# A change to a kernel

A Trainium2 kernel in raw Bass. Each change is traced through the code before it is run; then its result is given, and at the end why.

## The inputs

From the reference program:

~~~python
kernel_name = 'mk_cond_seq_d2_seqx_r4_b43e31'
~~~

The reference program's inputs, by name, type and shape:

~~~text
x: float32 [32, 256, 256]
cond_1024: float32 [32, 256]
L0_cond_w_norm1: float32 [256]
L0_cond_t1_w1: float32 [256, 256]
L0_cond_t1_b1: float32 [256]
L0_cond_t1_w2: float32 [256, 512]
L0_cond_t1_b2: float32 [512]
L0_cond_w_norm2: float32 [256]
L0_cond_t2_w1: float32 [256, 256]
L0_cond_t2_b1: float32 [256]
L0_cond_t2_w2: float32 [256, 512]
L0_cond_t2_b2: float32 [512]
L0_cond_wq: float32 [256, 256]
L0_cond_bq: float32 [256]
L0_cond_wk: float32 [256, 256]
L0_cond_bk: float32 [256]
L0_cond_wv: float32 [256, 256]
L0_cond_bv: float32 [256]
L0_cond_wo: float32 [256, 256]
L0_cond_bo: float32 [256]
L0_cond_w_gate: float32 [256, 1024]
L0_cond_w_up: float32 [256, 1024]
L0_cond_w_down: float32 [1024, 256]
L1_cond_ln_g: float32 [256]
L1_cond_ln_b: float32 [256]
L1_cond_Wg: float32 [256, 256]
L1_cond_bg: float32 [256]
L1_cond_Wb: float32 [256, 256]
L1_cond_bb: float32 [256]
L1_cond_Wqkv: float32 [768, 256]
L1_cond_bqkv: float32 [768]
L1_cond_Wp: float32 [256, 256]
L1_cond_bp: float32 [256]
L1_cond_W1: float32 [1024, 256]
L1_cond_b1: float32 [1024]
L1_cond_W2: float32 [256, 1024]
L1_cond_b2: float32 [256]
~~~

## The kernel

This version passes the check below. Parts that the changes do not touch are left out, as marked.

~~~python
from contextlib import ExitStack
import numpy as np
import concourse.bass as bass
from concourse import mybir
ALU = mybir.AluOpType
ACT = mybir.ActivationFunctionType
AX_X = mybir.AxisListType.X
F32 = mybir.dt.float32
F32R = mybir.dt.float32r
P = 128
B = 32
S = 256
# ... lines 13 to 25 left out
RING = 3
FIRST_LOOPED, LAST_LOOPED = 3, 30
LAST_ITERATION = B + 2
# ... lines 29 to 51 left out
class Events:
    def __init__(self, sem, layer):
        self.x_loaded = sem(f"x_loaded{layer}")
        self.res_loaded = sem(f"res_loaded{layer}")
        self.stored = sem(f"stored{layer}")
# ... lines 57 to 76 left out
        self.turnedA = sem(f"turnedA{layer}")
        self.affineA = sem(f"affineA{layer}")
        self.highA = sem(f"highA{layer}")
        self.lowA = sem(f"lowA{layer}")
# ... lines 81 to 92 left out
        if layer == 0:
# ... lines 94 to 97 left out
            self.lowB = sem(f"lowB{layer}")
# ... lines 99 to 104 left out
            self.multed = sem(f"multed{layer}")
# ... lines 106 to 109 left out
            self.ffn_added1 = sem(f"ffn_added1{layer}")
# ... lines 111 to 116 left out
def build_program(nc, x, w_all, w_small, vecs, condT, rows, tables, out):
    mid = nc.dram_tensor("mid", (B, S, D), F32, kind="Internal").ap()
    gs_rows = nc.dram_tensor("gs_rows", (B, 2 * D), F32, kind="Internal").ap()
    with ExitStack() as ctx:
# ... lines 121 to 126 left out
        with nc.sbuf_tensor("stacks01", [P, RING - 1, SLOTS, 2, S], F32), \
             nc.sbuf_tensor("stage12", [P, 2, WCOLS], F32) as stage12:
            pass
        stack = sb("stack", [P, RING, SLOTS, 2, S], F32R)
# ... lines 131 to 137 left out
        val = sb("val", [P, RING, TT, H, HD + 1])
# ... lines 139 to 207 left out
        ev = [Events(sem, 0), Events(sem, 1)]
# ... lines 209 to 222 left out
        def ring_uses(L):
            n = ev[L]
            if L == 0:
                uses = [("out", -2, n.res_added, 1, 1), ("d0", -3, n.ffn_added0, 1, 1), ("q0", 1, n.qk_biased, 4, 2),
                        ("q1", 1, n.qk_biased, 4, 4), ("TB", -2, n.affineB, 2, 2), ("d1", -3, n.ffn_added1, 1, 1),
                        ("mA", 0, n.m_taken, 2, 1), ("V", 1, n.v_taken, 1, 1),
                        ("G0", -2, n.gelued, 4, 1), ("U0", -2, n.multed, 4, 1), ("mB", 0, n.m_taken, 2, 2),
                        ("G1", -2, n.gelued, 4, 2), ("o0", -1, n.o_normed, 2, 1), ("o1", -1, n.o_normed, 2, 2),
                        ("U1", -2, n.multed, 4, 2), ("TA", 2, n.affineA, 2, 2), ("G2", -2, n.gelued, 4, 3), ("U2", -2, n.multed, 4, 3),
                        ("oT", -1, n.a_low, 1, 1), ("G3", -2, n.gelued, 4, 4), ("U3", -2, n.multed, 4, 4)]
            else:
                uses = [("o0", -2, n.o_normed, 2, 1), ("o1", -2, n.o_normed, 2, 2), ("q0", 1, n.qk_biased, 4, 2),
                        ("oT", -2, n.a_low, 1, 1), ("q1", 1, n.qk_biased, 4, 4), ("out", -2, n.res_added, 1, 1),
                        ("mA", 0, n.m_taken, 2, 1), ("TA", 2, n.affineA, 2, 2), ("V", 1, n.v_taken, 1, 1),
# ... lines 237 to 250 left out
        def wait_dense(eng, L, i, name):
            if is_last_ffn(L, i, name):
                k = LAST_FFN.index(name)
                if k >= 2:
                    wait(eng, (ev[0].multed if k % 2 else ev[0].gelued), B - 1, PAIRS, k // 2)
# ... lines 256 to 259 left out
            for back in range(1, 2 * n):
                k = u - 3 * back
                it, slot = k // n, k % n
                _, off, s, per, c = uses[slot]
# ... lines 264 to 271 left out
        def peeled(step, first, last):
            for i in range(first, last):
                step(i, i % RING)
        def looped(eng, step):
            with eng.Fori(FIRST_LOOPED, LAST_LOOPED - RING + 1, RING) as r:
                for j in range(RING):
                    step(r + j, (FIRST_LOOPED + j) % RING)
        block = ctx.enter_context(nc.Block())
        @block.tensor
        def _(pe):
# ... lines 282 to 312 left out
            def layer(L):
                n = ev[L]
# ... lines 315 to 363 left out
                def project_qk(i, m, b, t, q):
                    o = dense(L, i, m, f"q{t}")
                    if q == 0:
                        if t == 0:
                            wait(pe, n.highA, b, 1, 1)
                            wait(pe, n.lowA, b, 1, 1)
# ... lines 370 to 406 left out
                def ffn_in(i, m, b, name, w_h, w_l, p, made):
                    o = dense(L, i, m, name)
                    if name == "G0":
                        wait(pe, n.highB, b, 1, 1)
                        wait(pe, n.lowB, b, 1, 1)
# ... lines 412 to 417 left out
                def ffn_out(i, m, b, tt, part):
# ... lines 419 to 431 left out
                def ffn_gate(i, m, p):
                    if act_of(i - 2):
                        ffn_in(i, m, i - 2, f"G{p}", wh[1], wl[1], p, n.gate_made)
                def ffn_up(i, m, p):
                    if act_of(i - 2):
                        ffn_in(i, m, i - 2, f"U{p}", wh[2], wl[2], p, n.up_made)
                def ffn_pair(i, m, p):
                    ffn_gate(i, m, p)
                    ffn_up(i, m, p)
                def dense_work(i, m, h):
                    if L == 0:
# ... lines 443 to 445 left out
                        if h in (1, 3, 7, 10) and act_of(i - 3):
                            ffn_out(i, m, i - 3, h // 7, h in (3, 10))
# ... lines 448 to 456 left out
                    else:
# ... lines 458 to 460 left out
                            project_qk(i, m, i + 1, 0, h - 2)
                        if h == 4 and act_of(i - 2):
                            x_turn(i, m, i - 2, "oT", attn, n.o_normed, TT, n.a_turned)
                        if h in (6, 8) and act_of(i + 1):
                            project_qk(i, m, i + 1, 1, h // 8)
                        if h in (7, 10) and act_of(i - 2):
                            project_out(i, m, i - 2, h // 10)
                        if h == 9 and act_of(i):
                            max_turn(i, m, i, 0)
                        if h == 11 and act_of(i + 2):
                            x_turn(i, m, i + 2, "TA", xnA[L], n.scaledA, TT, n.turnedA)
                        if h in (12, 14) and act_of(i + 1):
                            project_v(i, m, i + 1, h // 14)
                def first_part(i, m, woven=None):
                    r_s, r_t = m, (m - 1) % RING
                    for h in range(H):
                        if act_of(i):
                            scores(i, r_s, h)
                        if act_of(i - 1):
                            scores_t(i - 1, r_t, h)
                            if h in (5, 9, 13):
                                pv(i - 1, r_t, h // 4 - 1)
                        dense_work(i, m, h)
                        if woven is not None:
                            woven(h)
                def second_part(i, m):
                    r_t = (m - 1) % RING
                    if L == 0:
                        ffn_pair(i, m, 0)
                    if act_of(i):
                        max_turn(i, m, i, 1)
                    if act_of(i - 1):
                        pv(i - 1, r_t, 3)
                    if L == 0:
                        ffn_gate(i, m, 1)
                        if act_of(i - 1):
                            o_turn(i, m, i - 1, 0)
                            o_turn(i, m, i - 1, 1)
                        ffn_up(i, m, 1)
                        if act_of(i + 2):
                            x_turn(i, m, i + 2, "TA", xnA[L], n.scaledA, TT, n.turnedA)
                        ffn_pair(i, m, 2)
                        if act_of(i - 1):
                            x_turn(i, m, i - 1, "oT", attn, n.o_normed, TT, n.a_turned)
                        ffn_pair(i, m, 3)
# ... lines 506 to 513 stand in the diff
            net_in(0)
            net_out(0)
            pe.wait_ge(rest_in, 16 * 4)
            net_in(1)
            for m in range(4):
                for k in range(KT):
                    last = mm(bank[1][:, m * B:(m + 1) * B], small[:, k, C_GB + m * P:C_GB + (m + 1) * P], cond[:, k, :],
                              start=k == 0, stop=k == KT - 1)
            last.then_inc(gb_made, 1)
            peeled(step[0], -2, -1)
            pe.wait_ge(split_h[0], 1)
            pe.wait_ge(split_l[0], 1)
            peeled(step[0], -1, 0)
            net_out(1)
            pe.wait_ge(mods, 1)
            for k in range(4):
                last = turn(bank[2][0:B, k * P:(k + 1) * P], mod[:, 4 + k // 2, k % 2, :])
            last.then_inc(gs_turned, 1)
            bias_row(0, stage[0])
            peeled(step[0], 0, 1)
            pe.wait_ge(presets, 6)
            pe.wait_ge(ones_in, 16 * 2 * RING)
            pe.wait_ge(gs_copied, 1)
            pe.wait_ge(row_split, 1)
            peeled(step[0], 1, 2)
            for c in range(1, 4):
                pe.wait_ge(split_h[c], 1)
# ... lines 541 to 552 stand in the diff
            pe.wait_ge(ev[0].affineB, 2 * B)
            pe.wait_ge(ev[0].ffn_added0, B - 1)
            pe.wait_ge(ev[0].ffn_added1, B - 1)
            pe.wait_ge(split2_h, 1)
            pe.wait_ge(split2_l, 1)
            peeled(step[1], -1, 0)
            pe.wait_ge(row_split, 2)
            def last_ffn(h):
                if h in (0, 4, 7):
                    ffn_gate(B + 1, 0, (0, 4, 7).index(h) + 1)
                if h in (1, 5, 10):
                    ffn_up(B + 1, 0, (1, 5, 10).index(h) + 1)
                if h in (13, 15):
                    for part in range(2):
                        ffn_out(B + 2, 0, B - 1, (h - 13) // 2, part)
            step1(0, 0, last_ffn)
            pe.wait_ge(ev[0].ffn_added0, B)
            pe.wait_ge(ev[0].ffn_added1, B)
            peeled(step[1], 1, FIRST_LOOPED)
            looped(pe, step[1])
            peeled(step[1], LAST_LOOPED, LAST_ITERATION + 1)
        @block.vector
        def _(dve):
            V = nc.vector
            links = [0]
            def link(ins):
                ins.then_inc(chain, 1)
                links[0] += 1
                dve.wait_ge(chain, links[0])
            V.memset(ones[:, :], 1.0).then_inc(consts, 1)
            V.memset(zero[:, :], 0.0).then_inc(presets, 1)
            V.memset(mhalf[:, :], -0.5).then_inc(presets, 1)
            V.memset(val[:, :, :, :, :], 1.0).then_inc(presets, 1)
            V.memset(o_bank[:, :], 0.0).then_inc(presets, 1)
            V.memset(mx[:, :, :, :], 0.0).then_inc(presets, 1)
            dve.wait_ge(consts, 3)
            V.tensor_copy(ones_r[:, :], ones[0:2, 0:P]).then_inc(presets, 1)
            def net_hidden(net):
                dve.wait_ge(z_exp, net + 1)
                link(V.tensor_scalar(tmp_s[:, 2:4, :], tmp_s[:, 2:4, :], 1.0, None, ALU.add))
                link(V.reciprocal(tmp_s[:, 2:4, :], tmp_s[:, 2:4, :]))
                if net == 1:
                    dve.wait_ge(mod_made, 1)
                V.tensor_tensor(hT[:, :, :], tmp_s[:, 0:2, :], tmp_s[:, 2:4, :], ALU.mult).then_inc(hidden, 1)
            def net_mods(net):
                dve.wait_ge(mod_made, net + 1)
# ... lines 599 to 619 left out
            def layer(L):
                n = ev[L]
# ... lines 622 to 702 left out
                def add_ffn(i, m, b, tt):
# ... lines 704 to 707 left out
                    V.tensor_tensor(x_ffn[:, tt, :], o[:, 0:D], x_ffn[:, tt, :], ALU.add).then_inc(n.ffn_added1 if tt else n.ffn_added0, 1)
                def gate_up(i, m, b, p):
# ... lines 710 to 712 left out
                    V.tensor_tensor(gated[:, p % 2, :, :], gated[:, p % 2, :, :], o[:, :].rearrange("p (t n) -> p t n", t=2),
                                    ALU.mult).then_inc(n.multed, 1)
                def hid_lower(b, p):
# ... lines 716 to 719 left out
                def input_halves(i):
                    def used(b=i + 1):
                        wait(dve, n.v_made, b, 1, 1)
                    halves(i + 2, nah, nal, n.affineA, n.highA, n.lowA, used)
                def ffn_mult(i, m, p):
                    if act_of(i - 2):
                        gate_up(i, m, i - 2, p)
                        hid_lower(i - 2, p)
                def more_of_layer1(i, m, h):
# ... lines 729 to 734 left out
                    if h in (4, 11) and act_of(i - 3):
                        add_ffn(i, m, i - 3, h // 11)
                    if h in (6, 8) and act_of(i + 1):
                        times_cos(i + 1, h // 8)
                    if h == 7 and act_of(i - 2):
                        def usedb(b=i - 3):
                            wait(dve, n.up_made, b, 4, 4)
                        halves(i - 2, nbh, nbl, n.affineB, n.highB, n.lowB, usedb)
                    if h in (10, 13) and act_of(i + 1):
                        qk_lower(i + 1, h // 13)
                def more_of_layer2(i, m, h):
                    if h in (1, 2) and act_of(i - 2):
                        norm_o(i, m, i - 2, h - 1)
                    if h == 5 and act_of(i - 2):
                        attn_low(i, m, i - 2)
                    if h in (6, 13) and act_of(i + 1):
                        qk_lower(i + 1, h // 13)
                    if h == 7 and act_of(i + 2):
                        stats(i + 2, 0, x_in, n.msA)
                    if h == 9 and act_of(i + 2):
                        wait(dve, n.turnedA, i + 1, 1, 1)
                        scale_x(i + 2, 0, x_in, xnA[L], n.rstdA, n.scaledA)
                    if h == 11 and act_of(i - 2):
                        add_res(i, m, i - 2)
                    if h == 12 and act_of(i - 2):
                        stats(i - 2, 1, x_mid, n.msB)
                    if h == 14 and act_of(i - 2):
                        wait(dve, n.finished, i - 3, 1, 1)
                        scale_x(i - 2, 1, x_mid, xn2, n.rstdB, n.scaledB)
                    if h == 15 and act_of(i + 2):
                        input_halves(i)
                def first_part(i, m, woven=None):
                    for h in range(H):
                        if act_of(i):
                            maxima(i, h)
                        if L == 0:
                            more_of_layer1(i, m, h)
                        else:
                            more_of_layer2(i, m, h)
                        if woven is not None:
                            woven(h)
                def second_part(i, m):
                    if L == 0:
                        if act_of(i + 2):
                            stats(i + 2, 0, x_in, n.msA)
                        ffn_mult(i, m, 0)
                        if act_of(i + 2):
                            scale_x(i + 2, 0, x_in, xnA[L], n.rstdA, n.scaledA)
                        if act_of(i - 1):
                            norm_o(i, m, i - 1, 0)
                            norm_o(i, m, i - 1, 1)
                        ffn_mult(i, m, 1)
                        if act_of(i - 2):
                            gate_up(i, m, i - 2, 2)
                        if act_of(i + 2):
                            input_halves(i)
                        if act_of(i - 2):
                            hid_lower(i - 2, 2)
                        if act_of(i - 1):
                            attn_low(i, m, i - 1)
                        ffn_mult(i, m, 3)
# ... lines 796 to 803 stand in the diff
            dve.wait_ge(staged[0], 16)
            dve.wait_ge(split_h[0], 1)
            V.tensor_tensor(wl[0][:, :], stage[0], wh[0][:, :].bitcast(F32), ALU.subtract).then_inc(split_l[0], 1)
            net_mods(0)
            peeled(step[0], -2, -1)
            net_hidden(1)
            dve.wait_ge(rest_in, 16 * 4)
            peeled(step[0], -1, 0)
            net_mods(1)
            dve.wait_ge(gb_made, 1)
            for m in range(4):
                col = (V_BG if m < 2 else V_BB) + m % 2
                last = V.tensor_scalar(bvb[:, 0, m * B:(m + 1) * B], bank[1][:, m * B:(m + 1) * B],
                                       vec[:, col:col + 1], None, ALU.add)
            link(last)
            for t in range(KT):
                V.tensor_scalar(mod[:, 4, t, :], bvb[:, 0, t * B:(t + 1) * B], vec[:, V_LNG + t:V_LNG + t + 1], None, ALU.mult)
                last = V.scalar_tensor_tensor(out=mod[:, 5, t, :], in0=bvb[:, 0, t * B:(t + 1) * B],
                                              scalar=vec[:, V_LNB + t:V_LNB + t + 1],
                                              in1=bvb[:, 0, (2 + t) * B:(3 + t) * B], op0=ALU.mult, op1=ALU.add)
            last.then_inc(mods, 1)
            dve.wait_ge(mods, 1)
            spread(0)
            dve.wait_ge(gs_turned, 1)
            V.tensor_copy(gs_part[0:B, :, :], bank[2][0:B, :].rearrange("b (t n) -> b t n", t=TT)).then_inc(gs_copied, 1)
            dve.wait_ge(gs_stored, 16)
# ... lines 830 to 839 stand in the diff
            gate_up(B + 1, 0, B - 1, 0)
            hid_lower(B - 1, 0)
            row_parts(1)
            peeled(step[1], -1, 0)
            def last_ffn(h):
                if h in (2, 6, 11):
                    gate_up(B + 1, 0, B - 1, (2, 6, 11).index(h) + 1)
                if h in (3, 7, 12):
                    hid_lower(B - 1, (3, 7, 12).index(h) + 1)
            step1(0, 0, last_ffn)
            add_ffn(B + 2, 0, B - 1, 0)
            add_ffn(B + 2, 0, B - 1, 1)
            peeled(step[1], 1, FIRST_LOOPED)
            looped(dve, step[1])
            peeled(step[1], LAST_LOOPED, LAST_ITERATION + 1)
        @block.scalar
        def _(act):
            A = nc.scalar.activation
            def net_exp(net):
                act.wait_ge(z_made, net + 1)
                if net == 1:
                    act.wait_ge(hidden, 1)
                for m in range(KT):
                    A(tmp_s[:, m, :], bank[0][:, (net * 2 + m) * B:(net * 2 + m + 1) * B], ACT.Identity,
                      bias=vec[:, V_B1[net] + m:V_B1[net] + m + 1]).then_inc(z_taken, 1)
                act.wait_ge(z_taken, 2 * net + 2)
                A(tmp_s[:, 2:4, :], tmp_s[:, 0:2, :], ACT.Exp, scale=-1.0).then_inc(z_exp, 1)
            def high_weights(c):
                act.wait_ge(staged[c], 16)
                A(wh[c][:, :], stage[c], ACT.Copy).then_inc(split_h[c], 1)
            def layer(L):
                n = ev[L]
                def exps(b, h):
                    g, j = h // 4, h % 4
                    wait(act, n.t_made, b, H, h + 1)
                    if j == 0:
                        wait(act, n.pv_made, b, 4, g - 1)
                    A(probs[:, g % 2, :, j, :], t_bank[h % 2][:, :].rearrange("p (k q) -> p k q", k=TT), ACT.Exp,
                      scale=HD ** -0.5 if L == 0 else 1.0).then_inc(n.exped, 1)
                def take_o(b, g):
                    wait(act, n.pv_made, b, 4, g + 1)
                    if g == 0:
                        wait(act, n.o_turned, b - 1, 2, 2)
                    A(oT[:, g, :], o_bank[:, 0:S], ACT.Copy).then_inc(n.o_taken, 1)
                def affine(i, m, b, name, which, made, done, free):
                    o = dense(L, i, m, name)
# ... lines 886 to 917 left out
                def take_v(i, m, b, r):
                    o = dense(L, i, m, "V")
                    wait(act, n.v_made, b, 1, 1)
                    wait(act, n.pv_made, b - RING, 4, 4)
                    A(val[:, r, :, :, 0:HD], o[:, :].rearrange("p (t h c) -> p t h c", t=TT, h=H),
                      ACT.Copy).then_inc(n.v_taken, 1)
                def gelu(i, m, b, p):
# ... lines 925 to 930 left out
                def hid_higher(b, p):
                    wait(act, n.multed, b, 4, p + 1)
                    wait(act, n.down_made, b - 1, 2, 2)
                    A(hid_h[:, 2 * p:2 * p + 2, :], gated[:, p % 2, :, :], ACT.Copy).then_inc(n.h_high, 1)
                def input_affine(i, m):
                    def free_a(b=i + 1):
                        wait(act, n.lowA, b, 1, 1)
                        if L == 0:
                            wait(act, n.lowB, b - 3, 1, 1)
                    affine(i, m, i + 2, "TA", 0 if L == 0 else 4, n.turnedA, n.affineA, free_a)
                def more_of_layer1(i, m, h):
                    if h in (3, 5) and act_of(i + 1):
                        qk_bias(i, m, i + 1, h // 5)
                    if h == 6 and act_of(i - 2):
                        def free_b(b=i + 1):
                            wait(act, n.lowA, b, 1, 1)
# ... lines 947 to 951 left out
                    if h == 15 and act_of(i + 1):
                        take_v(i, m, i + 1, (m + 1) % RING)
                def more_of_layer2(i, m, h):
                    if h in (4, 9) and act_of(i + 1):
                        qk_bias(i, m, i + 1, h // 9)
                    if h == 5 and act_of(i - 2):
                        attn_high(i, m, i - 2)
                    if h in (5, 11) and act_of(i + 1):
                        qk_higher(i + 1, h // 11)
                    if h == 10 and act_of(i):
                        take_m(i, m, i, 0)
                    if h == 12 and act_of(i + 2):
                        input_affine(i, m)
                    if h == 15 and act_of(i + 1):
                        take_v(i, m, i + 1, (m + 1) % RING)
                def ffn_gelu(i, m, p):
                    if act_of(i - 2):
                        gelu(i, m, i - 2, p)
                def ffn_high(i, p):
                    if act_of(i - 2):
                        hid_higher(i - 2, p)
                def first_part(i, m, woven=None):
                    for h in range(H):
                        if act_of(i - 1):
                            exps(i - 1, h)
                            if h in (6, 10, 14):
                                take_o(i - 1, h // 4 - 1)
                        if L == 0:
                            more_of_layer1(i, m, h)
                        else:
                            more_of_layer2(i, m, h)
                        if woven is not None:
                            woven(h)
                def second_part(i, m):
                    if L == 0:
                        ffn_gelu(i, m, 0)
                    if act_of(i):
                        take_m(i, m, i, 1)
                    if act_of(i - 1):
                        take_o(i - 1, 3)
                    if L == 0:
                        ffn_high(i, 0)
                        ffn_gelu(i, m, 1)
                        ffn_high(i, 1)
                        if act_of(i + 2):
                            input_affine(i, m)
                        ffn_gelu(i, m, 2)
                        if act_of(i - 1):
                            attn_high(i, m, i - 1)
                        ffn_high(i, 2)
                        ffn_gelu(i, m, 3)
                        ffn_high(i, 3)
# ... lines 1004 to 1011 stand in the diff
            high_weights(0)
            act.wait_ge(mods1, 1)
            peeled(step[0], -2, -1)
            net_exp(1)
            high_weights(1)
            act.wait_ge(presets, 6)
            peeled(step[0], -1, 0)
            high_weights(2)
            high_weights(3)
            act.wait_ge(mods1, 2)
# ... lines 1022 to 1031 stand in the diff
            act.wait_ge(ev[1].lowA, 1)
            first_part0(B + 1, (B + 1) % RING)
            gelu(B + 1, 0, B - 1, 0)
            hid_higher(B - 1, 0)
            act.wait_ge(ev[0].lowB, B)
            peeled(step[1], -1, 0)
            def last_ffn(h):
                if h in (0, 4, 8):
                    gelu(B + 1, 0, B - 1, h // 4 + 1)
                if h in (3, 7, 12):
                    hid_higher(B - 1, (3, 7, 12).index(h) + 1)
            step1(0, 0, last_ffn)
            peeled(step[1], 1, FIRST_LOOPED)
            looped(act, step[1])
            peeled(step[1], LAST_LOOPED, LAST_ITERATION + 1)
        @block.gpsimd
        def _(pool):
            G = nc.gpsimd
            G.memset(ident[:, :], 0.0).then_inc(consts, 1)
            pool.wait_ge(consts, 2)
            G.affine_select(out=ident[:, :], in_=ident[:, :], compare_op=ALU.not_equal, fill=1.0, base=0,
                            pattern=[[-1, P]], channel_multiplier=1).then_inc(consts, 1)
            pool.wait_ge(presets, 2)
            def low_weights(c):
                pool.wait_ge(staged[c], 16)
                pool.wait_ge(split_h[c], 1)
                G.tensor_tensor(wl[c][:, :], stage[c], wh[c][:, :].bitcast(F32), ALU.subtract).then_inc(split_l[c], 1)
            def layer(L):
                n = ev[L]
                def root(b, which, made, done, used, per):
                    wait(pool, made, b, 6, 6)
                    wait(pool, used, b - 1, per, per)
                    G.tensor_tensor(rstd[which][:, :], ms[which][:, :], mhalf[:, :], ALU.pow).then_inc(done, 1)
                def rope_sum(b, t):
                    wait(pool, n.swapped[t], b, 64, 64)
                    G.tensor_tensor(swaps[t], swaps[t], rope[:, 1:2, :].broadcast_to([P, 2, S]), ALU.mult).then_inc(n.sins, 1)
# ... lines 1068 to 1074 stand in the diff
                        root(i - 2, 1, n.msB, n.rstdB, n.scaledB, 2)
                        if L == 1:
                            wait(pool, n.gs_loaded, i - 2, 16, 16)
                            wait(pool, n.stored, i - 3, 16, 16)
                            G.tensor_tensor(x_outs[1], x_mid[:, :, :], gs[:, 1:2, :].broadcast_to([P, TT, D]),
                                            ALU.add).then_inc(n.shifted, 1)
                            wait(pool, n.scaledB, i - 2, 2, 2)
                            G.tensor_tensor(x_ffn[:, :, :], x_ffn[:, :, :], gs[:, 0:1, :].broadcast_to([P, TT, D]),
                                            ALU.mult).then_inc(n.scaled_row, 1)
# ... lines 1084 to 1089 stand in the diff
                            rope_sum(i + 1, 1)
                        if act_of(i + 2):
                            root(i + 2, 0, n.msA, n.rstdA, n.scaledA, 2)
                        if act_of(i - 2):
                            wait(pool, n.stored, i - 3, 16, 16)
                            wait(pool, n.res_added, i - 2, 1, 1)
                            G.tensor_tensor(x_ffn[:, :, :], x_mid[:, :, :], zero[:, :].unsqueeze(2).broadcast_to([P, TT, D]),
                                            ALU.add).then_inc(n.ffn_copied, 1)
                return step
            step = [layer(0), layer(1)]
            peeled(step[0], -2, -1)
            low_weights(1)
            pool.wait_ge(rest_in, 16 * 4)
            peeled(step[0], -1, 0)
            low_weights(2)
# ... lines 1105 to 1112 stand in the diff
            peeled(step[1], LAST_LOOPED, LAST_ITERATION + 1)
        @block.sync
        def _(sp):
            def layer(L):
                n = ev[L]
                src = x if L == 0 else mid
                dst = mid if L == 0 else out
                def tokens(d, b):
                    return d[at(b), :, :].rearrange("a (t p) d -> p (a t) d", p=P)
                def load_x(b):
                    wait(sp, n.turnedA if L == 0 else n.scaledA, b - 1, 1 if L == 0 else 2, 1 if L == 0 else 2)
                    sp.dma_start(x_in[:, :, :], tokens(src, b)).then_inc(n.x_loaded, 16)
                def load_res(b):
                    wait(sp, n.res_added, b - 1, 1, 1)
                    sp.dma_start(x_res[:, :, :], tokens(src, b)).then_inc(n.res_loaded, 16)
                def load_gs(b):
                    wait(sp, n.finished, b - 1, 1, 1)
                    sp.dma_start(gs.rearrange("p a n -> p (a n)"),
                                 gs_rows[at(b), :].partition_broadcast(P)).then_inc(n.gs_loaded, 16)
                def swap(b, t):
                    wait(sp, n.qk_biased, b, 4, 2 * t + 2)
                    for q in range(4):
                        sp.dma_start(swaps[t][32 * q:32 * q + 32, :, :],
                                     qk[32 * (q ^ 1):32 * (q ^ 1) + 32, t, :, :]).then_inc(n.swapped[t], 16)
                def build_stack(b, r, t):
                    wait(sp, n.qk_low, b, 2, t + 1)
                    wait(sp, n.t_made, b - RING, H, H)
                    for par in range(2):
                        for piece, js in enumerate((slice(1, 3), slice(1, 4, 2), slice(0, 3, 2))):
                            p0 = 64 * par + HD * piece
                            sp.dma_start(stack[p0:p0 + HD, r, HALF * t:HALF * (t + 1), :, :].bitcast(F32),
                                         qk_hl[64 * par:64 * par + 64, t, js, :].bitcast(F32))\
                              .then_inc(n.stack0 if t == 0 else n.stack1, 16)
                def max_rows(b, r, half):
                    wait(sp, n.m_taken, b, 2, half + 1)
                    sp.dma_start(stack[ROWS:P:64, r, HALF * half:HALF * (half + 1), 0, :].bitcast(F32),
                                 mxT[:, half, :].bitcast(F32)).then_inc(n.rows0 if half == 0 else n.rows1, 16)
                def store(b):
                    wait(sp, n.ffn_added1 if L == 0 else n.finished, b, 1, 1)
                    sp.dma_start(tokens(dst, b), x_outs[L][:, :, :]).then_inc(n.stored, 16)
                def step(i, m):
                    if L == 0:
                        if act_of(i + 2):
                            load_x(i + 2)
                        if act_of(i - 1):
                            load_res(i - 1)
                        if act_of(i + 1):
                            swap(i + 1, 0)
                            swap(i + 1, 1)
                        if act_of(i - 3):
                            store(i - 3)
                        if act_of(i + 1):
                            build_stack(i + 1, (m + 1) % RING, 0)
                        if act_of(i):
                            max_rows(i, m, 0)
                        if act_of(i + 1):
                            build_stack(i + 1, (m + 1) % RING, 1)
                    else:
                        if act_of(i + 2):
                            load_x(i + 2)
                        if act_of(i - 2):
                            load_gs(i - 2)
                        if act_of(i - 3):
                            store(i - 3)
                        if act_of(i + 1):
                            build_stack(i + 1, (m + 1) % RING, 0)
                        if act_of(i):
                            max_rows(i, m, 0)
                        if act_of(i - 1):
                            load_res(i - 1)
                        if act_of(i + 1):
                            build_stack(i + 1, (m + 1) % RING, 1)
                    if act_of(i):
                        max_rows(i, m, 1)
                return step
            def ones_rows(r):
                for par in range(2):
                    p0 = 64 * par + ROWS
                    sp.dma_start(stack[p0:p0 + 1, r, :, 1, :].bitcast(F32), ones[0:SLOTS, :]).then_inc(ones_in, 16)
            step = [layer(0), layer(1)]
            half = 1024
            for dst, src in ((vec[:, :], vecs), (cond[:, :, :], condT),
                             (small[:, :, 0:D], w_small[:, :, 0:D]),
                             (small[:, :, 2 * D:4 * D], w_small[:, :, 2 * D:4 * D])):
                sp.dma_start(dst, src).then_inc(first_in, 16)
            peeled(step[0], -2, -1)
            sp.dma_start(stage[0], w_all[0]).then_inc(staged[0], 16)
            for dst, src in ((small[:, :, D:2 * D], w_small[:, :, D:2 * D]), (small[:, :, half:], w_small[:, :, half:]),
                             (rope[:, :, :], tables), (bo_row, rows)):
                sp.dma_start(dst, src).then_inc(rest_in, 16)
            for c in range(1, 4):
                sp.dma_start(stage[c], w_all[c]).then_inc(staged[c], 16)
            sp.wait_ge(consts, 3)
            for r in range(RING - 1):
                ones_rows(r)
            peeled(step[0], -1, 0)
            sp.wait_ge(gs_copied, 1)
            sp.dma_start(gs_rows, gs_part[0:B, :, :].rearrange("b t n -> b (t n)")).then_inc(gs_stored, 16)
            peeled(step[0], 0, 1)
            sp.wait_ge(split_l[1], 1)
            sp.wait_ge(split_l[2], 1)
            ones_rows(RING - 1)
# ... lines 1215 to 1228 stand in the diff
            sp.wait_ge(ev[0].stored, 16 * B)
            peeled(step[1], 1, FIRST_LOOPED)
            looped(sp, step[1])
            peeled(step[1], LAST_LOOPED, LAST_ITERATION + 1)
            sp.wait_ge(ev[1].stored, 16 * B)
    return nc
def kernel(**inputs):
    import concourse.bacc as bacc
    from concourse.bass_utils import run_bass_kernel_spmd
    g = {k: np.asarray(v) for k, v in inputs.items()}
    perm = channel_of_partition()
    def tiles(w):
        return w.reshape(-1, P, w.shape[1]).transpose(1, 0, 2)
    def attention(wq, wk, wv, wo):
        cols = [w[:, perm[t]] for t in range(KT) for w in (wq, wk)]
        return tiles(np.concatenate(cols + [wv, wo], axis=1)).reshape(P, WCOLS)
    qkv = g["L1_cond_Wqkv"].reshape(H, HD, 3, D)
    q1, k1, v1 = (qkv[:, :, j].reshape(D, D).T for j in range(3))
    w_all = np.stack([
        attention(g["L0_cond_wq"], g["L0_cond_wk"], g["L0_cond_wv"], g["L0_cond_wo"]),
        tiles(g["L0_cond_w_gate"]).reshape(P, WCOLS),
        tiles(g["L0_cond_w_up"]).reshape(P, WCOLS),
        tiles(g["L0_cond_w_down"]).reshape(P, WCOLS),
        attention(q1, k1, v1, g["L1_cond_Wp"].T),
    ])
    w_small = tiles(np.concatenate([g["L0_cond_t1_w1"], g["L0_cond_t2_w1"], g["L0_cond_t1_w2"], g["L0_cond_t2_w2"],
                                    g["L1_cond_Wg"].T, g["L1_cond_Wb"].T], axis=1))
    bqkv = g["L1_cond_bqkv"].reshape(H, HD, 3)
    bq1, bk1, bv1 = (bqkv[:, :, j].reshape(D) for j in range(3))
    vecs = []
    for bq, bk in ((g["L0_cond_bq"], g["L0_cond_bk"]), (bq1, bk1)):
        vecs += [b[perm[t]] for t in range(KT) for b in (bq, bk)]
    for name in (g["L0_cond_bv"], bv1, g["L0_cond_w_norm1"], g["L0_cond_w_norm2"], g["L0_cond_t1_b1"], g["L0_cond_t2_b1"],
                 g["L0_cond_t1_b2"], g["L0_cond_t2_b2"], g["L1_cond_ln_g"], g["L1_cond_ln_b"], g["L1_cond_bg"],
                 g["L1_cond_bb"]):
        vecs += list(name.reshape(-1, P))
    arrays = {
        "x": g["x"],
        "w_all": w_all,
        "w_small": w_small,
        "vecs": np.stack(vecs, axis=1),
        "condT": tiles(g["cond_1024"].T),
        "rows": np.stack([g["L0_cond_bo"], g["L1_cond_bp"]])[None],
        "tables": rope_tables(),
    }
# ... lines 1274 to 1283 left out
~~~

## The check

Each version is built for the chip and then run in the instruction-level simulator with its race detector on. The run must end, and the outputs must be finite and agree with the reference within bounds. A version can fail by a data race, a semaphore race, a deadlock, NaN or inf, wrong values, a read of memory that it has not written, or a refusal by the build. The simulator fills memory that was never written with NaN and refuses most reads of bytes that still belong to an earlier tile. The race detector takes semaphore waits and drains, with what follows from them, as order. Queue order serves between TensorE's matmuls and transposes, except in the row-tile case below; on another engine it does not order a compute instruction's write after an earlier compute instruction's read, whatever the distance. It also counts as data races, when nothing orders them, two engines on one PSUM bank and 32-partition quadrant, reads included; two matmuls from different row tiles of one tiling mode into one bank and quadrant; and two Pool instructions in which different Q7 cores both read or both write the same 16 partitions, the cores being counted from each operand's start partition. A wait on an engine's compute instruction covers its earlier compute instructions. Most reads of SBUF or PSUM bytes last written under another tensor's name are refused, padding included.

## Change 1, to the kernel above

~~~diff
--- before.py
+++ after.py
@@ -506,8 +506,9 @@
                 def step(i, m, woven=None):
                     first_part(i, m, woven)
                     second_part(i, m)
-                return step, first_part, ffn_gate, ffn_up, ffn_out
-            (step0, first_part0, ffn_gate, ffn_up, ffn_out), (step1, *_) = layer(0), layer(1)
+                return step, first_part, second_part, dense_work, ffn_gate, ffn_up, ffn_out
+            (step0, first_part0, second_part0, _, ffn_gate, ffn_up, ffn_out) = layer(0)
+            (step1, _, _, dense_work1, *_) = layer(1)
             step = [step0, step1]
             pe.wait_ge(consts, 3)
             pe.wait_ge(first_in, 16 * 4)
@@ -541,12 +542,16 @@
                 pe.wait_ge(split_l[c], 1)
             peeled(step[0], 2, FIRST_LOOPED)
             looped(pe, step[0])
-            peeled(step[0], LAST_LOOPED, B + 1)
-            pe.wait_ge(ev[0].multed, 4 * (B - 1))
-            peeled(step[1], -2, -1)
+            peeled(step[0], LAST_LOOPED, B)
+            def first_input(h):
+                if h == 11:
+                    pe.wait_ge(ev[0].ffn_added1, B - 2)
+                dense_work1(-2, 1, h)
+            first_part0(B, B % RING, first_input)
+            pe.wait_ge(ev[1].affineA, 2)
+            second_part0(B, B % RING)
             pe.wait_ge(staged2, 32)
             bias_row(1, stage2)
-            pe.wait_ge(ev[1].affineA, 2)
             first_part0(B + 1, (B + 1) % RING)
             ffn_gate(B + 1, 0, 0)
             ffn_up(B + 1, 0, 0)
@@ -796,8 +801,9 @@
                 def step(i, m, woven=None):
                     first_part(i, m, woven)
                     second_part(i, m)
-                return step, first_part, gate_up, hid_lower, add_ffn
-            (step0, first_part0, gate_up, hid_lower, add_ffn), (step1, *_) = layer(0), layer(1)
+                return step, first_part, more_of_layer2, gate_up, hid_lower, add_ffn
+            (step0, first_part0, _, gate_up, hid_lower, add_ffn) = layer(0)
+            (step1, _, more_of_layer2, *_) = layer(1)
             step = [step0, step1]
             dve.wait_ge(first_in, 16 * 4)
             net_hidden(0)
@@ -830,10 +836,10 @@
             row_parts(0)
             peeled(step[0], 0, FIRST_LOOPED)
             looped(dve, step[0])
-            peeled(step[0], LAST_LOOPED, B + 1)
+            peeled(step[0], LAST_LOOPED, B)
+            step0(B, B % RING, lambda h: more_of_layer2(-2, 1, h))
             dve.wait_ge(ev[0].o_turned, 2 * B)
             spread(1)
-            peeled(step[1], -2, -1)
             first_part0(B + 1, (B + 1) % RING)
             dve.wait_ge(split2_h, 1)
             V.tensor_tensor(wl[0][:, :], stage2, wh[0][:, :].bitcast(F32), ALU.subtract).then_inc(split2_l, 1)
@@ -1004,8 +1010,9 @@
                 def step(i, m, woven=None):
                     first_part(i, m, woven)
                     second_part(i, m)
-                return step, first_part, gelu, hid_higher
-            (step0, first_part0, gelu, hid_higher), (step1, *_) = layer(0), layer(1)
+                return step, first_part, more_of_layer2, gelu, hid_higher
+            (step0, first_part0, _, gelu, hid_higher) = layer(0)
+            (step1, _, more_of_layer2, *_) = layer(1)
             step = [step0, step1]
             act.wait_ge(first_in, 16 * 4)
             net_exp(0)
@@ -1022,10 +1029,12 @@
             act.wait_ge(mods, 1)
             peeled(step[0], 0, FIRST_LOOPED)
             looped(act, step[0])
-            peeled(step[0], LAST_LOOPED, B + 1)
-            act.wait_ge(ev[0].lowA, B)
-            act.wait_ge(ev[0].lowB, B - 1)
-            peeled(step[1], -2, -1)
+            peeled(step[0], LAST_LOOPED, B)
+            def first_input(h):
+                if h == 12:
+                    act.wait_ge(ev[0].lowB, B - 1)
+                more_of_layer2(-2, 1, h)
+            step0(B, B % RING, first_input)
             act.wait_ge(staged2, 32)
             act.wait_ge(ev[0].out_made, B)
             A(wh[0][:, :], stage2, ACT.Copy).then_inc(split2_h, 1)
@@ -1068,7 +1077,7 @@
                     wait(pool, n.sins, b, 2, t + 1)
                     wait(pool, n.coss, b, 2, t + 1)
                     G.tensor_tensor(qk[:, t, :, :], qk[:, t, :, :], swaps[t], ALU.add).then_inc(n.roped, 1)
-                def step(i, m):
+                def step(i, m, woven=None):
                     if L == 1 and act_of(i + 2):
                         root(i + 2, 0, n.msA, n.rstdA, n.scaledA, 2)
                     if act_of(i - 2):
@@ -1084,6 +1093,8 @@
                             wait(pool, n.scaled_row, i - 2, 1, 1)
                             wait(pool, n.shifted, i - 2, 1, 1)
                             G.tensor_tensor(x_outs[1], x_outs[1], x_ffn[:, :, :], ALU.add).then_inc(n.finished, 1)
+                    if woven is not None:
+                        woven()
                     if L == 0:
                         if act_of(i + 1):
                             rope_sum(i + 1, 0)
@@ -1105,8 +1116,8 @@
             low_weights(3)
             peeled(step[0], 0, FIRST_LOOPED)
             looped(pool, step[0])
-            peeled(step[0], LAST_LOOPED, B + 1)
-            peeled(step[1], -2, -1)
+            peeled(step[0], LAST_LOOPED, B)
+            step[0](B, B % RING, lambda: step[1](-2, 1))
             peeled(step[0], B + 1, LAST_ITERATION + 1)
             peeled(step[1], -1, FIRST_LOOPED)
             looped(pool, step[1])
@@ -1215,14 +1226,15 @@
             sp.wait_ge(row_split, 1)
             peeled(step[0], 1, FIRST_LOOPED)
             looped(sp, step[0])
-            peeled(step[0], LAST_LOOPED, B + 1)
+            peeled(step[0], LAST_LOOPED, B)
+            sp.wait_ge(ev[0].turnedA, B)
+            sp.wait_ge(ev[0].stored, 16 * (B - 3))
+            peeled(step[1], -2, -1)
+            peeled(step[0], B, B + 1)
             sp.wait_ge(ev[0].pv_made, 4 * B)
             sp.dma_start(stage2, w_all[4]).then_inc(staged2, 16)
             sp.wait_ge(ev[0].o_turned, 2 * B)
             sp.dma_start(bo_row, rows).then_inc(staged2, 16)
-            sp.wait_ge(ev[0].turnedA, B)
-            sp.wait_ge(ev[0].stored, 16 * (B - 3))
-            peeled(step[1], -2, -1)
             peeled(step[0], B + 1, B + 2)
             peeled(step[1], -1, 1)
             peeled(step[0], B + 2, LAST_ITERATION + 1)
~~~

### Trace

1. Hunks in the diff's order.
 - PE returns: `layer` now also returns `second_part` and `dense_work`.
 - PE tail: layer-0 step B=32 becomes `first_part0` with `dense_work1(-2, 1, h)` woven in, then `second_part0`. The wait `multed` >= 4*(B-1) goes, `ffn_added1` >= B-2 comes at h=11, and `affineA` >= 2 moves ahead of the second part. Touches one ring PSUM bank.
 - DVE returns and tail: layer 1's first input (`stats`, `scale_x`, `input_halves`) is woven into step 32; `spread(1)` now follows it.
 - ACT returns and tail: `input_affine` of layer 1 is woven at h=12; the `lowA` >= B wait goes, and `lowB` >= B-1 moves to h=12.
 - Pool: `woven` parameter; `step[1](-2, 1)` runs inside step 32.
 - SP: layer-1 `load_x(0)` moves before layer-0 step 32 and before the `stage2` load.

2. Do the Python names fit? PE returns seven values; layer 0 unpacks seven, and layer 1 unpacks with `*_`. DVE returns six and unpacks six; ACT returns five and unpacks five. `step(i, m, woven=None)` on Pool still accepts the two-argument calls in `peeled` and `looped`. Since -2 % 3 = 1, `m=1` equals what `peeled` passed.

3. What is woven at i=-2? On PE, visible branches need act_of(-4), act_of(-1), act_of(-2) or act_of(0); only act_of(0) holds, so only h=11 acts: `x_turn(i, m, i + 2, "TA", ...)`. The condition in lines 458-460 is left out. DVE acts at h=7, 9 and 15; ACT at h=12; Pool runs `root(0, 0, ...)` only; SP runs `load_x(0)` only.

4. Which bank does the new TA write, and is it free? The printed head of layer 1's list puts TA at slot 7. Counting the dense work gives n=10 (o0, o1, q0, oT, q1, out, mA, TA, V, mB), the tail of the list being left out. Then u = -20+7 = -13, residue 2 mod 3. Layer 0 has 21 slots, so a slot's residue is its bank class: class 2 holds q0(2), d1(5), G0(8), G1(11), U1(14), U2(17), U3(20). In step 32, q0 would be b=33, inactive. d1 is b=29, written by `ffn_out` at h=7 and 10 and read by DVE `add_ffn` at h=11, which brings `ffn_added1` to 30. The new wait is B-2 = 30 exactly. Layer 1's own `wait_dense` finds no earlier active use, so this explicit line carries the ordering.

5. Who uses that bank next? G0 of b=30, first in `second_part0`. Before it stands `pe.wait_ge(ev[1].affineA, 2)`, so both ACT reads of TA are complete. Between h=12 and h=15 of step 32, no class 2 use is active. No collision there.

6. Could the removed `multed` >= 124 have protected `bias_row(1, stage2)`? Its bank is in left-out lines. Two facts bound it: `row_parts(1)` on DVE comes after `gate_up(B + 1, 0, B - 1, 0)`, while PE writes out, d0, TB and d1 into all three ring banks before waiting `row_split` 2. A ring bank would be overwritten unread, so the target is outside the ring. If it is `o_bank`, the last reader is `take_o(31, 3)`; PE's `o_turn(31, ...)` in step 32 consumes all groups of `oT`, which needs that take. If it is a score or transpose bank, the last `exps(31, 15)` precedes `take_o(31, 3)` on ACT, and `maxima` of b=31 belongs to step 31. PE has those through the same chain.

7. Is ACT's lost `lowA` >= 32 missed? The affine output is shared by TA and TB, as `free_a` shows by waiting both `lowA` and `lowB`. `lowA` reaches 32 on DVE in step 29; `lowB` reaches 31 in step 32 at h=7. ACT's h=12 wait on `lowB` >= 31 sits on the same DVE queue later, and a wait on an engine's compute instruction covers its earlier compute instructions. The old two waits are therefore both met.

8. Does DVE at h=15 overwrite `nah`/`nal` under PE? Layer 0's last reader is `project_v` of b=31 in step 30. `used()` has b=-1 and waits nothing, but `halves` waits layer-1 `affineA`, after `turnedA` by PE at h=11, which is later than that reader on PE. `nbh`/`nbl`, read by G/U of b=30, are a separate pair: layer 0 itself writes `nah` while G/U still read them.

9. Small state: `ms[0]` and `rstd[0]`. Layer 0's last `root` is b=31 in step 29; DVE consumed `rstdA` before its `scale_x(31)`, so writing `ms[0]` at h=7 follows Pool's read. Pool writes `rstd[0]` after layer-1 `msA` = 6, which covers DVE's older reads. The woven root lies between `root(30, 1)` and `ffn_copied(30)`; which buffer `xnA[1]` names is left out. Old code already wrote it while step-33 hidden data was live, and DVE has seen `affineB` of b=30 by h=7, later than ACT's reads in step 31.

10. Does the early load hold? SP waits `turnedA` >= 32 and `stored` >= 464, i.e. 29 stores, the last being store(28) in step 31, already issued. `mid` row 0 has landed; the Trainium skill's DMA page makes the full completion count the proof of landing. `x_in` was last used by layer 0's turn of b=31. Store(29) is issued after that wait, so no later increment can fill it.

11. Can the new waits form a cycle? Chain: PE second part <- ACT h=12 <- PE h=11 <- DVE h=9 <- Pool root <- DVE h=7 <- SP `load_x(0)` <- store(28), from step 31. ACT's `lowB` 31 <- DVE h=7 <- ACT's TB at h=6. PE h=11 also needs DVE h=11, which needs PE h=10 and earlier. DVE h=15 needs ACT h=12. SP's later `load_res(31)` needs `add_res(30)`; store(29) needs DVE h=11; Pool's `ffn_copied(30)` then needs store(29). The `stage2` load needs `pv_made` 128 from PE's second part, while nothing before it needs `staged2`. Every edge goes backwards.

12. `spread(1)` after the input work: on PE `bias_row(1, stage2)` comes only after `second_part0(B, B % RING)`, and `spread(0)` likewise followed two input steps. It keeps `o_turned` >= 64.

13. Forecast: no fault followed to the end. The riskiest access is layer 1's TA in the class 2 bank inside layer 0's step; `ffn_added1` >= B-2 closes its front and `affineA` >= 2 its back. Remaining doubt lies in left-out aliases and the bank of `bias_row`.

Verdict before the run: it passes the check (chance of passing: 82 in 100).

### Result

The version passed the check.

## Why change 1 passed

A near version deadlocked:

~~~text
DeadlockException: Deadlock detected!
simulate(): machine quiescent with 9 timeline(s) still parked — deadlock:
  Core 0: DVE waits for PL, PL waits for DVE.
  The program has branches, so an instruction said to be still to come may never run.
  Core 0: DVE is stuck at I-6904 (TensorScalarPtr, kernel.py:658): rstdB0 (Sem163) is 30 and must be >= 31. PL I-10266 (TensorTensor, kernel.py:1073) would add 1, but comes 2 instructions after I-10263, where PL is stuck; 1 more instruction would add to it.
[cut]
~~~

From that version to this one:

~~~diff
--- before.py
+++ after.py
@@ -1078,5 +1078,5 @@
                     wait(pool, n.coss, b, 2, t + 1)
                     G.tensor_tensor(qk[:, t, :, :], qk[:, t, :, :], swaps[t], ALU.add).then_inc(n.roped, 1)
-                def step(i, m):
+                def step(i, m, woven=None):
                     if L == 1 and act_of(i + 2):
                         root(i + 2, 0, n.msA, n.rstdA, n.scaledA, 2)
@@ -1094,4 +1094,6 @@
                             wait(pool, n.shifted, i - 2, 1, 1)
                             G.tensor_tensor(x_outs[1], x_outs[1], x_ffn[:, :, :], ALU.add).then_inc(n.finished, 1)
+                    if woven is not None:
+                        woven()
                     if L == 0:
                         if act_of(i + 1):
@@ -1116,6 +1118,6 @@
             looped(pool, step[0])
             peeled(step[0], LAST_LOOPED, B)
-            peeled(step[1], -2, -1)
-            peeled(step[0], B, LAST_ITERATION + 1)
+            step[0](B, B % RING, lambda: step[1](-2, 1))
+            peeled(step[0], B + 1, LAST_ITERATION + 1)
             peeled(step[1], -1, FIRST_LOOPED)
             looped(pool, step[1])
~~~

The place that the near version broke is Pool's order around layer 0's step 32. Its woven call runs layer 1's `root(0, 0, ...)`, which waits for layer 1's `msA`. DVE now makes that at `h == 7` of the same step, through `lambda h: more_of_layer2(-2, 1, h)`.

The near version ran `peeled(step[1], -2, -1)` on Pool before `peeled(step[0], B, LAST_ITERATION + 1)`. Its message shows DVE waiting for `rstdB0` to reach 31 while it is 30, and the Pool instruction that would add 1, I-10266, standing 2 instructions after the stuck I-10263. The 31st increment belongs to b = 30, so it is `root(i - 2, 1, ...)` of step 32. I-10263 is likely layer 1's root, held on the `msA` wait. DVE's `scale_x` for b = 30 is in left-out lines; the message implies that it precedes the woven `stats`.

`step[0](B, B % RING, lambda: step[1](-2, 1))`, with `woven()` after the `root(i - 2, 1, ...)` block, issues `root(30, 1)` first and opens the cycle.

`woven()` also precedes the `ffn_copied` copy, which waits for store 29 and so for DVE's `h == 11` add. Behind that copy, the woven root would hold DVE's `h == 9` `scale_x`: a cycle by the code, not run. The rule, in-order queues with blocking waits, comes from code and message.

On a chip. No chip run of this version is shown, and a pass in the simulator leaves that open.

The trace in hindsight. Step 9 decided it without using it: it places the woven root "between `root(30, 1)` and `ffn_copied(30)`", the order that the near version lacked. Step 11 lists the later edges and the `ffn_copied(30)` to store(29) to `h=11` chain, but leaves out DVE's wait for `rstdB` of b = 30, the edge that deadlocked; that `scale_x` lies in left-out lines.

Step 4's recount holds: -20 + 7 = -13, class 2, and B-2 = 30. It rests on the left-out tail of layer 1's list and the left-out bank rule in `dense`.

Steps 6, 9 and 12 also lean on left-out lines (`bias_row`'s bank, `xnA[1]`, `spread`). The pass settles those doubts for the simulator only.

To carry over. When another layer's step is woven into a step across several engines, check on each queue that a newly blocking wait stands after every increment the other engine needs before it can satisfy that wait, and before any instruction that waits on work which itself needs what stands behind that wait.
